# A change to a kernel

A Trainium2 kernel in raw Bass. Each change is traced through the code before it is run; then its result is given, and at the end why.

## The inputs

From the reference program:

~~~python
kernel_name = 'mk_gnn_ffn_d1_gnn_r8_321a0a'
~~~

The reference program's inputs, by name, type and shape:

~~~text
x: float32 [6250, 512]
src: int32 [106250]
dst: int32 [106250]
L0_gnn_W_self: float32 [512, 512]
L0_gnn_b_self: float32 [512]
L0_gnn_W_neigh: float32 [512, 512]
L0_gnn_gamma: float32 [512]
L0_gnn_beta: float32 [512]
L0_gnn_alpha: float32 []
L0_ffn_gate_weight: float32 [16, 512]
L0_ffn_w1: float32 [16, 256, 512]
L0_ffn_w2: float32 [16, 512, 256]
~~~

## The kernel

This version passes the check below. Parts that the changes do not touch are left out, as marked.

~~~python
import concourse.bass as bass
from concourse import mybir
from contextlib import ExitStack
P = 128
N, D, EXPERTS, FF = 6250, 512, 16, 256
EDGES = 106250
CHUNKS = D // P
TILES = -(-N // P)
TAIL = N - (TILES - 1) * P
# ... lines 10 to 22 stand in the diff
DUMMY = EXPERTS * CAP
SCALE = 1024.0
# ... lines 25 to 31 stand in the diff
    return CREDIT - ring + i + 1
def masks(q, n):
    return HALF * q + n
class Count:
    def __init__(self, eng, sem, start):
        self.eng, self.sem, self.start, self.n = eng, sem, start, 0
    def link(self, ins):
        ins.then_inc(self.sem, 1)
        self.n += 1
        self.eng.wait_ge(self.sem, self.start + self.n)
class Part:
    def __init__(self, q, par, n=HALF, rows=P):
        self.q, self.par, self.n, self.rows = q, par, n, rows
    def tile(self, b):
        return HALF * self.q + b
def build(nc, x, src, dst, w_self, b_self, w_neigh, gamma, beta, alpha, gate_t, w1_t, w2_t, out):
    f32, f16, bf16, i32 = mybir.dt.float32, mybir.dt.float16, mybir.dt.bfloat16, mybir.dt.int32
    ALU = mybir.AluOpType
    ACT = mybir.ActivationFunctionType
    X = mybir.AxisListType.X
    ds = bass.ds
    ctx = ExitStack()
    with ctx:
        def sem(name):
            return ctx.enter_context(nc.semaphore(name))
        def sems(name, n):
            return [sem(f"{name}{i}") for i in range(n)]
        def sb(name, shape, dt=f32):
            return ctx.enter_context(nc.sbuf_tensor(name, shape, dt))
        table = nc.dram_tensor("table", [N, 2 * D], f16).ap()
        self_d = nc.dram_tensor("self_d", [TILES * P, D], f32).ap()
        bucket = nc.dram_tensor("bucket", [DUMMY + P, 2 * D], f16).ap()
        w1_parts = nc.dram_tensor("w1_parts", [EXPERTS * P, CHUNKS * 2 * FF], f16).ap()
# ... lines 65 to 72 left out
        ident = sb("ident", [P, P])
        identh = sb("identh", [P, P], f16)
        identb = sb("identb", [P, P], bf16)
        ones = sb("ones", [P, P])
        before = sb("before", [P, EXPERTS + 1])
        before16 = sb("before16", [P, P], bf16)
        ones16 = sb("ones16", [P, P], bf16)
# ... lines 80 to 86 stand in the diff
        nmr = sb("nmr", [P, TILES])
        inv = sb("inv", [P, TILES])
        first = sb("first", [P, TILES, EXPERTS], bf16)
        second = sb("second", [P, TILES, EXPERTS], bf16)
        top = sb("top", [P, 2, TILES])
        stats = sb("stats", [P, UNROLL, 6])
        mv = sb("mv", [P, 2 * UNROLL, 2])
# ... lines 94 to 101 left out
        WORK = 18320
        work = sb("work", [P, WORK])
        place = [0]
        def cut(words, start=None):
            if start is not None:
                place[0] = start
            a = place[0]
            place[0] += words
            assert place[0] <= WORK, place[0]
            return work[:, a:a + words]
# ... lines 112 to 142 stand in the diff
        wst = cut((2 * D + EXPERTS) * CHUNKS, RAW_AT)
# ... lines 144 to 150 stand in the diff
        stage = cut(CHUNKS * FF).rearrange("p (c n) -> p c n", c=CHUNKS)
        staged = cut(CHUNKS * FF).bitcast(f16).rearrange("p (c a n) -> p c a n", c=CHUNKS, a=2)
        assert place[0] <= RAW_AT + (2 * D + EXPERTS) * CHUNKS
        D_AT = WORK - 11130
        scaled = cut(2 * D, D_AT).rearrange("p (b n) -> p b n", b=2)
        aggt = cut(2 * D).bitcast(f16).rearrange("p (b a c n) -> p b a c n", b=2, a=2, c=CHUNKS)
        sbuf = cut(2 * D).rearrange("p (b n) -> p b n", b=2)
# ... lines 158 to 167 left out
        row = cut(4 * HALF).bitcast(i32).rearrange("p (h k b) -> p h k b", h=2, k=2)
# ... lines 169 to 194 left out
        after = old[:, STACKED:STACKED + 4 * 448].bitcast(f32)
# ... lines 196 to 200 left out
        mean, y16 = spare[:, 0:FF], spare[:, FF:FF + D]
        ps = ctx.enter_context(nc.psum_tensor("ps", [P, 8, 512], f32))
        def bank16(b, dt=f16):
            return ps[:, b, :].bitcast(dt)
# ... lines 205 to 217 stand in the diff
        d_stat, d_hn, d_gm, d_bt, d_pr, d_lk, d_x1 = [sem(f"d_{n}") for n in ("stat", "hn", "gm", "bt", "pr", "lk", "x1")]
        d_x2, d_x2l, d_t2, d_xt = [sem(f"d_{n}") for n in ("x2", "x2l", "t2", "xt")]
        d_lg, d_mask, d_pos, d_row = [sem(f"d_{n}") for n in ("lg", "mask", "pos", "row")]
        d_sc1, d_sc2 = sems("d_sc1", HALF), sems("d_sc2", HALF)
        e_w1 = sem("e_w1")
        e_cnt, e_n, e_base, e_reach, e_list, e_done, e_fill = [sem(f"e_{n}") for n in
                                                               ("cnt", "n", "base", "reach", "list", "done", "fill")]
        f_x = sems("f_x", RING)
        f_t, f_xt, f_mm, f_hid, f_hot, f_acc, f_end = [sem(f"f_{n}") for n in
                                                      ("t", "xt", "mm", "hid", "hot", "acc", "end")]
        g_w2 = sems("g_w2", 4)
        g_mean, g_tr, g_trs, g_diag, g_y, g_ys, g_rep, g_yst = [sem(f"g_{n}") for n in
                                                               ("mean", "tr", "trs", "diag", "y", "ys", "rep", "yst")]
        g_ex, g_exd, g_soft, g_mixw, g_rt, g_rts, g_o, g_x, g_out = [sem(f"g_{n}") for n in
                                                                     ("ex", "exd", "soft", "mixw", "rt", "rts", "o", "x", "out")]
        v_link, r_link, k_link, p_link, q_link = sem("v_link"), sem("r_link"), sem("k_link"), sem("p_link"), sem("q_link")
# ... lines 234 to 250 left out
        def beside(eng, body):
            with eng.Fori(0, EXPERTS) as it:
                body(it, P, "max")
            with eng.Fori(EXPERTS, 2 * EXPERTS) as it:
                body(it, P, "split")
            with eng.Fori(2 * EXPERTS, TILES - 1) as it:
                body(it, P, None)
# ... lines 258 to 280 stand in the diff
                sp.dma_start(xin[0:rows, b, :], x[ds(i * P, rows), :]).then_inc(a_x[b], 16)
            def store_table(it, b, rows):
                i = UNROLL * it + b
                sp.wait_ge(a_lo, ready(i))
                sp.dma_start(table[ds(i * P, rows), :], tb[0:rows, b, :]).then_inc(a_st[b], 16)
            for b in range(UNROLL):
# ... lines 287 to 291 left out
            for b, (to, what) in enumerate(first_use):
                sp.dma_start(to, what).then_inc(a_st[b], 16)
            sp.dma_start(wn[:, :, :], w_neigh.rearrange("(c p) n -> p c n", p=P)).then_inc(v_st, 16)
            sp.dma_start(ws[:, 0:2, :], w_self[0:2 * P, :].rearrange("(c p) n -> p c n", p=P)).then_inc(c_ss, 16)
            sp.dma_start(ws[:, 2:4, :], w_self[2 * P:, :].rearrange("(c p) n -> p c n", p=P)).then_inc(c_rs, 16)
            with sp.Fori(0, ROUNDS - 1) as it:
                for b in range(UNROLL):
                    load_x(it + 1, b, P)
                    store_table(it, b, P)
            load_x(ROUNDS, 0, TAIL)
            for b in range(UNROLL):
                store_table(ROUNDS - 1, b, P)
# ... lines 304 to 331 stand in the diff
            def load_w1(lo, hi):
                for e in range(lo, hi):
                    sp.dma_start(w1[:, e, :, :, :].rearrange("p c a n -> p (c a n)"), w1_parts[e * P:(e + 1) * P, :]).then_inc(e_w1, 16)
            def load_d(nxt, cur, prev):
                if nxt:
                    for b in range(nxt.n):
                        i = nxt.tile(b)
                        sp.wait_ge(d_h, reuse(i, 2))
                        sp.dma_start(sbuf[0:nxt.rows, b % 2, :], self_d[ds(i * P, nxt.rows), :]).then_inc(d_s[b % 2], 16)
# ... lines 341 to 363 left out
            for e in range(EXPERTS):
                at = sp.value_load(fillrow[0:1, e:e + 1], min_val=e * CAP, max_val=e * CAP + N)
# ... lines 366 to 368 left out
            with sp.Fori(0, SLOTS // RING) as it:
                for b in range(RING):
                    k = RING * it + b
                    at = sp.value_load(rowk[0:1, ds(k, 1)], min_val=0, max_val=DUMMY)
                    sp.wait_ge(f_t, k + 1)
                    sp.dma_start(xf[:, b, :], bucket[ds(at, P), :]).then_inc(f_x[b], 16)
            sp.wait_ge(f_mm, SLOTS + RING)
            for e in range(EXPERTS):
                sp.dma_start(w2[:, e, :, :], w2_t[e, :, :].rearrange("(c p) n -> p c n", p=P)).then_inc(g_w2[e // 4], 16)
            def store_out(it, n, rows):
                for b in range(n):
                    i = UNROLL * it + b
                    sp.wait_ge(g_x, ready(i))
                    sp.dma_start(out[ds(i * P, rows), :], agg[0:rows, ds(i, 1), 0:D]).then_inc(g_out, 16)
            rounds(sp, store_out)
            sp.wait_ge(g_out, 16 * TILES)
        @block.gpsimd
# ... lines 386 to 397 stand in the diff
            pool.memset(top[:, :, :], 0.0)
            pool.memset(first[:, :, :], 0.0)
            pool.memset(second[:, :, :], 0.0)
            pool.memset(mv[:, :, :], 1.0)
            pool.iota(pick[:, :], pattern=[[-1, EXPERTS]], base=EXPERTS, channel_multiplier=0, **loose)
            pool.iota(ecap[:, :], pattern=[[CAP, EXPERTS]], base=0, channel_multiplier=0, **loose)
            pool.iota(steps49[:, :], pattern=[[P, TILES]], base=0, channel_multiplier=0, **loose)
            ln.link(pool.affine_select(out=ident[:, :], in_=ones[:, :], compare_op=ALU.is_equal, fill=0.0, base=0,
                                       pattern=[[-1, P]], channel_multiplier=1))
            pool.tensor_copy(identh[:, :], ident[:, :])
            pool.tensor_copy(identb[:, :], ident[:, :])
            pool.affine_select(out=before[:, :], in_=ones[:, 0:EXPERTS + 1], compare_op=ALU.is_gt, fill=0.0, base=0,
                               pattern=[[1, EXPERTS + 1]], channel_multiplier=-1)
            pool.affine_select(out=before16[:, :], in_=ones16[:, :], compare_op=ALU.is_gt, fill=0.0, base=0,
                               pattern=[[1, P]], channel_multiplier=-1)
            pool.affine_select(out=shift[:, :], in_=ones[0:EXPERTS, 0:EXPERTS + 1], compare_op=ALU.is_equal, fill=0.0,
                               base=-1, pattern=[[1, EXPERTS + 1]], channel_multiplier=-1).then_inc(s_const, 1)
            pool.memset(zero[:, :], 0.0)
            pool.memset(agg[:, DIRTY:TILES, :], 0.0).then_inc(s_zero, 1)
            for s in (a_lo, d_gm, d_bt, d_x2l):
                pool.sem_inc(s, CREDIT)
            def low(it, n, rows):
                for b in range(n):
                    i = UNROLL * it + b
                    pool.wait_ge(a_norm, ready(i))
                    pool.tensor_tensor(tb[0:rows, b, D:2 * D], xs[0:rows, b % HALF, :], tb[0:rows, b, 0:D],
                                       ALU.subtract).then_inc(a_lo, 1)
            rounds(pool, low)
# ... lines 426 to 437 stand in the diff
                               zero[n * share:(n + 1) * share, :].bitcast(f16)).then_inc(done, 16)
            def route(nxt, cur, prev):
                if nxt:
                    r = slice(0, nxt.rows)
                    for b in range(nxt.n):
                        i = nxt.tile(b)
                        slot = agg[r, ds(i, 1), 0:D]
                        pool.wait_ge(d_hn, ready(i))
                        pool.nop(nofuse=True)
                        pool.tensor_tensor(slot, slot, gammab[r, :].unsqueeze(1), ALU.mult).then_inc(d_gm, 1)
                    for b in range(nxt.n):
                        i = nxt.tile(b)
                        slot = agg[r, ds(i, 1), 0:D]
                        pool.wait_ge(d_gm, ready(i))
                        pool.nop(nofuse=True)
                        pool.tensor_tensor(slot, slot, betab[r, :].unsqueeze(1), ALU.add).then_inc(d_bt, 1)
                if prev:
                    pool.wait_ge(d_row, prev.q + 1)
                    pool.nop(nofuse=True)
                    for b in range(prev.n):
                        for k, done in ((0, d_sc1), (1, d_sc2)):
                            pool.indirect_dma_start(
                                out=bucket[:, :], in_=x2[0:prev.rows, b, :], in_offset=None,
                                out_offset=bass.IndirectOffsetOnAxis(ap=row[0:prev.rows, prev.par, k, b:b + 1], axis=0),
# ... lines 462 to 471 left out
            for k, pickd in enumerate((first, second)):
                last = pool.tensor_tensor(mixw[:, k, :, :], pickd[:, :, :], wide(k), ALU.mult)
# ... lines 474 to 477 left out
        def _(act):
            for s in (a_norm, d_sc, d_hi, d_hn, d_pr, d_x2, d_xt, g_rts):
                act.sem_inc(s, CREDIT)
            act.sem_inc(c_xt, 1)
            act.sem_inc(f_hid, RING)
            def norm(it, n, rows):
                for part in halves(it, n, rows):
                    act.wait_ge(a_stat, part.q + 1)
                    for m in range(part.n):
# ... lines 487 to 490 left out
                        act.activation(xs[0:rows, m, :], xin[0:rows, b, :], ACT.Identity,
                                       bias=gb[0:rows, 0, b:b + 1], scale=gs[0:rows, 0, b:b + 1])
                        act.wait_ge(a_st[b], 16 * (it + 1))
                        act.activation(tb[0:rows, b, 0:D], xin[0:rows, b, :], ACT.Identity,
# ... lines 495 to 512 stand in the diff
            act.activation(gwp[:, 0, :, :], gw[:, :, :], ACT.Copy, scale=wscale[:, 2:3]).then_inc(w_hi, 1)
            act.wait_ge(w_lo, 1)
            beside(act, side)
            act.wait_ge(d_inv, 1)
            def dense(nxt, cur, prev):
                def scale(b):
                    i, r = nxt.tile(b), slice(0, nxt.rows)
                    act.wait_ge(d_t, reuse(i, 2))
                    act.nop(nofuse=True)
                    act.activation(scaled[r, b % 2, :].unsqueeze(1), agg[r, ds(i, 1), 0:D], ACT.Copy,
                                   scale=inv[r, ds(i, 1)]).then_inc(d_sc, 1)
                def high(b):
                    i = nxt.tile(b)
                    act.wait_ge(d_t, ready(i))
# ... lines 527 to 529 left out
                def leaky(b):
                    i, r = cur.tile(b), slice(0, cur.rows)
                    slot = agg[r, ds(i, 1), 0:D]
# ... lines 533 to 551 left out
                if nxt:
                    act.wait_ge(d_stat, nxt.q + 1)
                    act.nop(nofuse=True)
                    for b in range(nxt.n):
                        i, r, c = nxt.tile(b), slice(0, nxt.rows), b
                        slot = agg[r, ds(i, 1), 0:D]
                        act.activation(slot, slot, ACT.Identity, bias=gb[r, nxt.par, c:c + 1],
                                       scale=gs[r, nxt.par, c:c + 1]).then_inc(d_hn, 1)
                if cur:
# ... lines 561 to 564 left out
                    def norm2(b):
# ... lines 566 to 570 left out
                        slot = agg[r, ds(i, 1), 0:D]
# ... lines 572 to 589 left out
            with act.Fori(0, SLOTS // RING) as it:
                for b in range(RING):
                    k = RING * it + b
                    act.wait_ge(f_mm, RING + k + 1)
                    act.wait_ge(f_acc, k + 1)
                    act.activation(hid[:, b, :], ps[:, 3 + b, 0:FF], ACT.Silu, scale=wscale[:, 7:8]).then_inc(f_hid, 1)
            act.wait_ge(g_tr, 1)
            act.copy(es2[:, 0:2 * EXPERTS], ps[:, 7, 0:2 * EXPERTS]).then_inc(g_trs, 1)
            def mix(it, n, rows):
                for b in range(n):
                    i = UNROLL * it + b
                    act.wait_ge(g_rt, ready(i))
                    act.wait_ge(g_o, reuse(i, 2))
                    act.copy(mixt[:, b % 2, 0:rows], ps[:, 1 + b % 2, 0:rows]).then_inc(g_rts, 1)
            rounds(act, mix)
        @block.tensor
# ... lines 606 to 612 stand in the diff
            pe.sem_inc(f_t, RING)
            pe.sem_inc(f_acc, RING)
# ... lines 615 to 636 stand in the diff
                pe.wait_ge(w_diag, turns)
                pe.matmul(ps[:, 6, 256:256 + 2 * n], ones[0:n, :], wpow[0:n, 4:4 + 2 * n], start=True, stop=True).then_inc(w_bc, 1)
            powers(3, wmax[:, 0:3], 1)
            pe.wait_ge(b_done, 1)
            def split_mm(to, left, right, n):
                last = None
                for c in range(n):
                    for a, w in ((0, 0), (0, 1), (1, 0)):
                        last = pe.matmul(to, left(a, c), right(w, c), start=c == 0 and a == 0 and w == 0,
                                         stop=c == n - 1 and a == 1)
# ... lines 647 to 662 stand in the diff
                for k in range(2 * CHUNKS):
                    last = pe.transpose(bank16(4)[:, k * P:k * P + rows], cxp[0:rows, k * P:(k + 1) * P], identh[0:rows, 0:rows])
                last.then_inc(c_t, 1)
            def side_project(i, rows):
                pe.wait_ge(c_xt, i + 2)
# ... lines 668 to 679 stand in the diff
                body(it, P, "max")
            powers(1, wmax[:, 2:3], 2)
            with pe.Fori(EXPERTS, TILES - 1) as it:
                body(it, P, None)
# ... lines 684 to 689 stand in the diff
                    i, r = nxt.tile(b), nxt.rows
                    pe.wait_ge(d_sc, ready(i))
                    pe.wait_ge(d_lo, reuse(i, 2))
                    for c in range(CHUNKS):
                        last = pe.transpose(ps[:, b % 2, c * P:c * P + r], scaled[0:r, b % 2, c * P:(c + 1) * P],
                                            ident[0:r, 0:r])
                    last.then_inc(d_t, 1)
                def project(b):
                    i, r = nxt.tile(b), nxt.rows
                    pe.wait_ge(d_lo, ready(i))
# ... lines 700 to 702 left out
                def turn_x2(b):
# ... lines 704 to 706 left out
                    for k in range(2 * CHUNKS):
                        last = pe.transpose(bank16(4 + b % 2)[:, k * P:k * P + r], x2[0:r, b, k * P:(k + 1) * P],
                                            identh[0:r, 0:r])
                    last.then_inc(d_t2, 1)
                def gate(b):
                    i, r = cur.tile(b), cur.rows
                    pe.wait_ge(d_xt, ready(i))
                    at = (cur.par * HALF + b) * EXPERTS
# ... lines 715 to 747 left out
            def turn(it, b):
# ... lines 749 to 781 left out
            for c in range(FF // P):
                last = pe.transpose(ps[:, 7, c * EXPERTS:(c + 1) * EXPERTS], mean[0:EXPERTS, c * P:(c + 1) * P],
# ... lines 784 to 786 left out
            for e in range(EXPERTS):
                if e % 4 == 0:
                    pe.wait_ge(g_w2[e // 4], 16 * 4)
                for c in range(FF // P):
                    last = pe.matmul(ps[0:EXPERTS, 0, :], diag[:, c, e, :], w2[:, e, c, :],
# ... lines 792 to 815 left out
        def _(dve):
            for s in (d_lo, d_h, d_lk, d_x1, g_x):
                dve.sem_inc(s, CREDIT)
            dve.sem_inc(c_sum, 2)
            dve.sem_inc(c_s, 1)
            dve.sem_inc(v_max, 1)
            dve.sem_inc(v_lo, 1)
# ... lines 823 to 857 stand in the diff
            MAGIC = 0x5f3759df
            CHAIN = 12
            def rstd_chain(ln, cols):
                v, g, f = var[:, 0:cols], guess[:, 0:cols], fix[:, 0:cols]
                ln.link(dve.tensor_scalar(f.bitcast(i32), v.bitcast(i32), 1, None, ALU.logical_shift_right))
                ln.link(dve.tensor_scalar(g.bitcast(i32), f.bitcast(i32), -1.0, float(MAGIC), ALU.mult, ALU.add))
                for _ in range(3):
# ... lines 865 to 868 left out
            def norm_a(it, n, rows):
                for part in halves(it, n, rows):
                    ln = Count(dve, v_link, count + part.q * A_LINKS)
                    r, c0 = slice(0, rows), part.par * HALF
                    for m in range(part.n):
                        b = c0 + m
                        dve.wait_ge(a_x[b], 16 * (it + 1))
                        last = dve.bn_stats(stats[r, m, :], xin[r, b, :])
                    ln.link(last)
                    dve.nop(nofuse=True)
                    for m in range(part.n):
                        last = dve.bn_aggr(mv[r, m, :], stats[r, m, :])
# ... lines 881 to 883 left out
                    at = ds(part.q * HALF, part.n)
# ... lines 885 to 910 left out
            for b in range(UNROLL):
                dve.wait_ge(a_st[b], 16)
# ... lines 913 to 915 left out
            dve.tensor_reduce(wmax[:, 2:3], flat(gw[:, :, :]), X, ALU.max, apply_absolute_value=True).then_inc(w_max, 1)
# ... lines 917 to 919 left out
            for k, (raw, parts) in enumerate(((ws, wsp), (wn, wnp), (gw, gwp))):
                last = dve.scalar_tensor_tensor(parts[:, 1, :, :], raw[:, :, :], wscale[:, k:k + 1], parts[:, 0, :, :],
                                                ALU.mult, ALU.subtract)
            last.then_inc(w_lo, 1)
            count += ln.n
# ... lines 925 to 967 stand in the diff
            dve.wait_ge(v_max, EXPERTS + 1)
            dve.tensor_reduce(wmax[:, 2:3], wmax[:, 3:3 + EXPERTS], X, ALU.max).then_inc(w_max, 1)
            powers(ln, 1, 3, 2)
            count += ln.n
            with dve.Fori(EXPERTS, 2 * EXPERTS) as it:
                body(it, P, "split")
            with dve.Fori(2 * EXPERTS, TILES - 1) as it:
                body(it, P, None)
# ... lines 976 to 981 stand in the diff
            ln = Count(dve, v_link, count)
            ln.link(dve.memset(run[:, 0, :], 0.0))
            ln.link(dve.tensor_scalar(inv[:, :], agg[:, :, D], 1.0, None, ALU.max))
# ... lines 985 to 987 left out
            def dense(nxt, cur, prev):
                def low(b):
                    i, r = nxt.tile(b), nxt.rows
                    dve.wait_ge(d_hi, ready(i))
# ... lines 992 to 1005 left out
                def add_residual(b):
                    i, r = cur.tile(b), slice(0, cur.rows)
                    slot = agg[r, ds(i, 1), 0:D]
# ... lines 1009 to 1018 left out
                for b in range(HALF):
# ... lines 1020 to 1025 left out
                    if cur and b < cur.n:
                        last = stats_x1(b)
                    if nxt and 0 < b <= nxt.n - 1:
                        last = stats_h(b - 1)
                if nxt:
                    add_self(nxt.n - 1)
                    last = stats_h(nxt.n - 1)
                if nxt or cur:
# ... lines 1034 to 1038 left out
                    for on, at in ((nxt, 0), (cur, HALF)):
                        if on:
                            for b in range(on.n):
                                last = dve.bn_aggr(mv[0:on.rows, UNROLL + at + b, :], stats[0:on.rows, at + b, :])
# ... lines 1043 to 1205 left out
~~~

## The check

Each version is built for the chip and then run in the instruction-level simulator with its race detector on. The run must end, and the outputs must be finite and agree with the reference within bounds. A version can fail by a data race, a semaphore race, a deadlock, NaN or inf, wrong values, a read of memory that it has not written, or a refusal by the build. The simulator fills memory that was never written with NaN and refuses most reads of bytes that still belong to an earlier tile.

## Change 1, to the kernel above

~~~diff
--- before.py
+++ after.py
@@ -10,13 +10,16 @@
 HALF = 4
 UNROLL = 2 * HALF
 ROUNDS = (TILES - 1) // UNROLL
-EDGE_TILES = -(-EDGES // P)
-EDGE_CHUNKS = -(-EDGE_TILES // P)
-STEPS = EDGE_TILES + TILES
-SHALF = 8
-GRING = 16
-BODY = 2 * SHALF
+GT = 4
+GE_EDGES = GT * P
+GROUPS = -(-EDGES // GE_EDGES)
+GROUP_CHUNKS = -(-GROUPS // P)
+STEPS = GROUPS + TILES
+GRING = 4
+BODY = 4
 STEP_ROUNDS = STEPS // BODY
+STEP_REST = STEPS - BODY * STEP_ROUNDS
+HOTS = BODY
 SLOTS = -(-2 * N // P) + EXPERTS
 RING = 3
 CAP = (TILES + 1) * P
@@ -25,7 +28,7 @@
 TOP = 2.0 ** 13
 EPS = 1e-5
 CREDIT = UNROLL
-assert STEPS % BODY == 0 and TILES == UNROLL * ROUNDS + 1 and SLOTS % RING == 0
+assert STEP_REST <= 2 and STEP_ROUNDS > TILES and TILES == UNROLL * ROUNDS + 1 and SLOTS % RING == 0
 def ready(i):
     return CREDIT + i + 1
 def reuse(i, ring):
@@ -80,7 +83,7 @@
         onesh = sb("onesh", [P, 1], f16)
         shift = sb("shift", [EXPERTS, EXPERTS + 1])
         iota_row = sb("iota_row", [P, P])
-        iota_p = sb("iota_p", [P, EDGE_CHUNKS])
+        iota_p = sb("iota_p", [P, GROUP_CHUNKS])
         pick = sb("pick", [P, EXPERTS])
         ecap = sb("ecap", [P, EXPERTS])
         rstd1 = sb("rstd1", [P, TILES])
@@ -112,31 +115,33 @@
         xin = cut(UNROLL * D, 0).rearrange("p (b n) -> p b n", b=UNROLL)
         xs = cut(HALF * D).rearrange("p (b n) -> p b n", b=HALF)
         tb = cut(UNROLL * D).bitcast(f16).rearrange("p (b n) -> p b n", b=UNROLL)
-        KW = STEPS + BODY
-        idx_all = cut(KW, WORK - 3 * KW).bitcast(i32)
-        dstrel = cut(KW)
-        jrow = cut(KW).bitcast(i32)
+        TABLES = GROUPS * GT + (STEPS + 2) * GT + 3 * STEPS + GROUP_CHUNKS * P
+        idx_all = cut(GROUPS * GT, WORK - TABLES).bitcast(i32)
+        dstrel = cut((STEPS + 2) * GT)
+        jrow, slotrow, readyrow = (cut(STEPS).bitcast(i32) for _ in range(3))
+        finrow = cut(GROUP_CHUNKS * P).bitcast(i32)
         scratch = agg[:, :, :].rearrange("p t n -> p (t n)")
         b_at = [0]
         def cut_b(words):
             b_at[0] += words
             return scratch[:, b_at[0] - words:b_at[0]]
-        srci = cut_b(EDGE_CHUNKS * P).bitcast(i32).rearrange("p (c e) -> p c e", c=EDGE_CHUNKS)
-        dsti = cut_b(EDGE_CHUNKS * P).bitcast(i32).rearrange("p (c e) -> p c e", c=EDGE_CHUNKS)
-        srcf = cut_b(EDGE_CHUNKS * P).rearrange("p (c e) -> p c e", c=EDGE_CHUNKS)
-        dstf = cut_b(EDGE_CHUNKS * P).rearrange("p (c e) -> p c e", c=EDGE_CHUNKS)
-        most = cut_b(EDGE_CHUNKS)
+        srci, dsti = (cut_b(GROUP_CHUNKS * GE_EDGES).bitcast(i32).rearrange("p (c e) -> p c e", c=GROUP_CHUNKS) for _ in range(2))
+        srcf, dstf = (cut_b(GROUP_CHUNKS * GE_EDGES).rearrange("p (c e) -> p c e", c=GROUP_CHUNKS) for _ in range(2))
+        most = cut_b(GROUP_CHUNKS)
         bounds = cut_b(TILES - 1)
-        passed = cut_b(EDGE_CHUNKS * (TILES - 1)).rearrange("p (c j) -> p c j", c=EDGE_CHUNKS)
+        passed = cut_b(GROUP_CHUNKS * (TILES - 1)).rearrange("p (c j) -> p c j", c=GROUP_CHUNKS)
         turn = cut_b(1)
         kvals = cut_b(STEPS)
         later = cut_b(STEPS)
         jall = cut_b(STEPS)
         tall = cut_b(STEPS)
-        hit = cut_b(2 * STEPS).rearrange("p (a k) -> p a k", a=2)
+        tint = cut_b(STEPS).bitcast(i32)
+        hit = cut_b(GROUP_CHUNKS * STEPS).rearrange("p (c k) -> p c k", c=GROUP_CHUNKS)
+        upto = cut_b(GROUP_CHUNKS * STEPS).rearrange("p (c k) -> p c k", c=GROUP_CHUNKS)
+        fin = cut_b(GROUP_CHUNKS)
         DIRTY = -(-b_at[0] // (D + 1))
-        gath = cut(GRING * D, 0).bitcast(f16).rearrange("p (b n) -> p b n", b=GRING)
-        hot = cut(BODY * P // 2).bitcast(f16).rearrange("p (h b n) -> p h b n", h=2, b=SHALF)
+        gath = cut(GRING * GT * D, 0).bitcast(f16).rearrange("p (g w n) -> p g w n", g=GRING, w=GT)
+        hot = cut(HOTS * GT * P // 2).bitcast(f16).rearrange("p (h w n) -> p h w n", h=HOTS, w=GT)
         cxp = cut(D).bitcast(f16)
         RAW_AT = UNROLL * D + HALF * D + UNROLL * D
         assert place[0] <= RAW_AT
@@ -144,7 +149,7 @@
         ws, wn, gw = (wst[:, a * CHUNKS:b * CHUNKS].rearrange("p (c n) -> p c n", c=CHUNKS)
                       for a, b in ((0, D), (D, 2 * D), (2 * D, 2 * D + EXPERTS)))
         bself = cut(D)
-        assert place[0] <= WORK - 3 * KW
+        assert place[0] <= WORK - TABLES
         place[0] = RAW_AT
         cxt = cut(D).bitcast(f16).rearrange("p (a c n) -> p a c n", a=2, c=CHUNKS)
         cs = cut(D)
@@ -205,13 +210,13 @@
         s_const, s_zero, s_edge, s_pad = sem("s_const"), sem("s_zero"), sem("s_edge"), sem("s_pad")
         a_x, a_st = sems("a_x", UNROLL), sems("a_st", UNROLL)
         a_stat, a_norm, a_lo = sem("a_stat"), sem("a_norm"), sem("a_lo")
-        b_cmp, b_cnt, b_later, b_jb, b_hit, b_acc, b_done = [sem(f"b_{n}") for n in
-                                                             ("cmp", "cnt", "later", "jb", "hit", "acc", "done")]
+        b_cmp, b_cnt, b_later, b_jb, b_hit, b_fin, b_idx, b_rel, b_row, b_done = [
+            sem(f"b_{n}") for n in ("cmp", "cnt", "later", "jb", "hit", "fin", "idx", "rel", "row", "done")]
         w_max, w_tr, w_diag, w_bc, w_scale, w_hi, w_lo = [sem(f"w_{n}") for n in
                                                           ("max", "tr", "diag", "bc", "scale", "hi", "lo")]
         v_ld, v_max, v_hi, v_lo, v_st = [sem(f"v_{n}") for n in ("ld", "max", "hi", "lo", "st")]
-        c_g = sems("c_g", GRING)
-        c_step, c_sum, c_hot = sem("c_step"), sem("c_sum"), sem("c_hot")
+        c_g = sems("c_g", GRING * GT)
+        c_step, c_sum, c_hot, c_ready, c_free = [sem(f"c_{n}") for n in ("step", "sum", "hot", "ready", "free")]
         c_xp, c_t, c_xt, c_mm, c_s, c_rs, c_ss = [sem(f"c_{n}") for n in ("xp", "t", "xt", "mm", "s", "rs", "ss")]
         d_s, d_r = sems("d_s", 2), sems("d_r", 2)
         d_inv, d_sc, d_t, d_hi, d_lo, d_mm, d_h = [sem(f"d_{n}") for n in ("inv", "sc", "t", "hi", "lo", "mm", "h")]
@@ -258,23 +263,26 @@
             body(TILES - 1, TAIL, None)
             with eng.Fori(TILES, STEP_ROUNDS) as it:
                 body(it, 0, None)
+            body(STEP_ROUNDS, 0, None, STEP_REST)
         def chunks16(a, rows):
             return a.rearrange("p (a c n) -> p a c n", a=2, c=CHUNKS)[:, :, :, 0:rows]
         block = ctx.enter_context(nc.Block())
         @block.sync
         def _(sp):
-            full = (EDGE_CHUNKS - 1) * P * P
-            rows_left = (EDGES - full) // P
-            rest = EDGES - full - rows_left * P
+            early = (GROUP_CHUNKS - 1) * P * GE_EDGES
+            whole = (EDGES - early) // GE_EDGES
+            half = whole - whole % 16
+            rest = EDGES - early - whole * GE_EDGES
             for a, t in ((src, srci), (dst, dsti)):
-                sp.dma_start(t[:, 0:EDGE_CHUNKS - 1, :],
-                             a[0:full].rearrange("(c p e) -> p c e", p=P, e=P)).then_inc(s_edge, 16)
+                sp.dma_start(t[:, 0:GROUP_CHUNKS - 1, :],
+                             a[0:early].rearrange("(c p e) -> p c e", p=P, e=GE_EDGES)).then_inc(s_edge, 16)
             sp.wait_ge(s_pad, 2)
             for a, t in ((src, srci), (dst, dsti)):
-                sp.dma_start(t[0:rows_left, EDGE_CHUNKS - 1, :],
-                             a[full:full + rows_left * P].rearrange("(p e) -> p e", e=P)).then_inc(s_edge, 16)
-                sp.dma_start(t[rows_left:rows_left + 1, EDGE_CHUNKS - 1, 0:rest],
-                             a[full + rows_left * P:EDGES].rearrange("(p e) -> p e", p=1)).then_inc(s_edge, 16)
+                for lo, hi in ((0, half), (half, whole)):
+                    sp.dma_start(t[lo:hi, GROUP_CHUNKS - 1, :],
+                                 a[early + lo * GE_EDGES:early + hi * GE_EDGES].rearrange("(p e) -> p e", e=GE_EDGES)).then_inc(s_edge, 16)
+                sp.dma_start(t[whole:whole + 1, GROUP_CHUNKS - 1, 0:rest],
+                             a[early + whole * GE_EDGES:EDGES].rearrange("(p e) -> p e", p=1)).then_inc(s_edge, 16)
             def load_x(it, b, rows):
                 i = UNROLL * it + b
                 sp.wait_ge(a_norm, reuse(i, UNROLL))
@@ -304,28 +312,19 @@
             store_table(ROUNDS, 0, TAIL)
             for b in range(UNROLL):
                 sp.wait_ge(a_st[b], 16 * (1 + ROUNDS + (b == 0)))
-            sp.wait_ge(w_lo, 1)
-            def side(it, rows, w1_turn):
-                if w1_turn == "max":
-                    sp.wait_ge(v_max, it + 1)
-                    sp.dma_start(stage[:, :, :], w1_t[:, ds(it * FF, FF)].rearrange("(c p) n -> p c n", p=P)).then_inc(v_ld, 16)
-                elif w1_turn == "split":
-                    sp.wait_ge(v_max, EXPERTS + 1)
-                    sp.wait_ge(v_lo, it - EXPERTS + 1)
-                    sp.dma_start(stage[:, :, :], w1_t[:, ds((it - EXPERTS) * FF, FF)].rearrange("(c p) n -> p c n", p=P)
-                                 ).then_inc(v_ld, 16)
-                if not rows:
-                    return
-                i = it
-                sp.wait_ge(c_t, i + 1)
-                sp.dma_start(cxp[0:rows, :], table[ds(i * P, rows), :]).then_inc(c_xp, 16)
-                if w1_turn == "split":
-                    sp.wait_ge(v_lo, it - EXPERTS + 2)
-                    sp.dma_start(w1_parts[ds((it - EXPERTS) * P, P), :], staged[:, :, :, :].rearrange("p c a n -> p (c a n)")
-                                 ).then_inc(v_st, 16)
-                sp.wait_ge(c_s, i + 2)
-                sp.dma_start(self_d[ds(i * P, rows), :], cs[0:rows, :]).then_inc(c_ss, 16)
-            beside(sp, side)
+            def arrived(g):
+                for w in range(GT):
+                    sp.wait_ge(c_g[g % GRING * GT + w], 16 * (g // GRING + 1))
+                sp.sem_inc(c_ready, 1)
+            sp.wait_ge(b_row, 1)
+            for g in range(GRING - 1):
+                arrived(g)
+            for g in range(GROUPS - GRING + 1):
+                if g < GROUPS - GRING:
+                    at = sp.value_load(finrow[0:1, g:g + 1], min_val=HOTS + 1, max_val=HOTS + STEPS)
+                    sp.wait_ge(c_step, at)
+                    sp.sem_inc(c_free, 1)
+                arrived(g + GRING - 1)
             sp.wait_ge(c_ss, 16 * (TILES + 1))
             sp.wait_ge(v_st, 16 * (EXPERTS + 1))
             sp.wait_ge(d_inv, 1)
@@ -386,12 +385,12 @@
         def _(pool):
             ln = Count(pool, p_link, 0)
             loose = dict(allow_small_or_imprecise_dtypes=True)
-            pool.memset(srci[:, EDGE_CHUNKS - 1, :], 0).then_inc(s_pad, 1)
-            pool.memset(dsti[:, EDGE_CHUNKS - 1, :], -1).then_inc(s_pad, 1)
+            pool.memset(srci[:, GROUP_CHUNKS - 1, :], 0).then_inc(s_pad, 1)
+            pool.memset(dsti[:, GROUP_CHUNKS - 1, :], -1).then_inc(s_pad, 1)
             pool.memset(ones[:, :], 1.0)
             ln.link(pool.memset(ones16[:, :], 1.0))
             pool.iota(iota_row[:, :], pattern=[[1, P]], base=0, channel_multiplier=0, **loose)
-            pool.iota(iota_p[:, :], pattern=[[P, EDGE_CHUNKS]], base=0, channel_multiplier=1, **loose)
+            pool.iota(iota_p[:, :], pattern=[[P, GROUP_CHUNKS]], base=0, channel_multiplier=1, **loose)
             pool.iota(bounds[:, :], pattern=[[P, TILES - 1]], base=P, channel_multiplier=0, **loose)
             pool.iota(kvals[:, :], pattern=[[1, STEPS]], base=0, channel_multiplier=0, **loose).then_inc(s_const, 1)
             pool.memset(onesh[:, :], 1.0)
@@ -426,12 +425,14 @@
             for b in range(UNROLL):
                 pool.wait_ge(a_st[b], 16 * (1 + ROUNDS + (b == 0)))
             pool.wait_ge(b_done, 1)
-            for k in range(STEPS):
-                if k >= GRING:
-                    pool.wait_ge(c_step, BODY + k - GRING + 1)
-                pool.indirect_dma_start(
-                    out=gath[:, k % GRING, :], out_offset=None, in_=table[:, :],
-                    in_offset=bass.IndirectOffsetOnAxis(ap=idx_all[:, k:k + 1], axis=0)).then_inc(c_g[k % GRING], 16)
+            for g in range(GROUPS):
+                if g >= GRING:
+                    pool.wait_ge(c_free, g - GRING + 1)
+                for w in range(GT):
+                    t = GT * g + w
+                    pool.indirect_dma_start(
+                        out=gath[:, g % GRING, w, :], out_offset=None, in_=table[:, :],
+                        in_offset=bass.IndirectOffsetOnAxis(ap=idx_all[:, t:t + 1], axis=0)).then_inc(c_g[g % GRING * GT + w], 16)
             share = P // (2 * HALF)
             for n, done in enumerate(d_sc1 + d_sc2):
                 pool.dma_start(bucket[DUMMY + n * share:DUMMY + (n + 1) * share, :],
@@ -495,18 +496,34 @@
                                        bias=gb[0:rows, 0, b:b + 1], scale=gs[0:rows, 0, b:b + 1]).then_inc(a_norm, 1)
             rounds(act, norm)
             act.wait_ge(b_done, 1)
-            def side(it, rows, w1_turn):
+            def side(it, rows, w1_turn, n=BODY):
+                if w1_turn == "max":
+                    act.wait_ge(v_max, it + 1)
+                    act.dma_start(stage[:, :, :], w1_t[:, ds(it * FF, FF)].rearrange("(c p) n -> p c n", p=P)).then_inc(v_ld, 16)
+                elif w1_turn == "split":
+                    act.wait_ge(v_max, EXPERTS + 1)
+                    act.wait_ge(v_lo, it - EXPERTS + 1)
+                    act.dma_start(stage[:, :, :], w1_t[:, ds((it - EXPERTS) * FF, FF)].rearrange("(c p) n -> p c n", p=P)
+                                  ).then_inc(v_ld, 16)
+                if not rows:
+                    return
+                i = it
+                act.wait_ge(c_t, i + 1)
+                act.dma_start(cxp[0:rows, :], table[ds(i * P, rows), :]).then_inc(c_xp, 16)
                 if w1_turn == "split":
                     act.wait_ge(w_scale, 2)
                     act.wait_ge(v_ld, 16 * (it + 1))
                     act.wait_ge(v_st, 16 * (it - EXPERTS + 1))
                     act.activation(staged[:, :, 0, :], stage[:, :, :], ACT.Copy, scale=wscale[:, 3:4]).then_inc(v_hi, 1)
-                if not rows:
-                    return
-                i = it
                 act.wait_ge(c_t, i + 2)
                 act.wait_ge(c_mm, i + 1)
                 act.copy(cxt[:, :, :, 0:rows], chunks16(bank16(4), rows)).then_inc(c_xt, 1)
+                if w1_turn == "split":
+                    act.wait_ge(v_lo, it - EXPERTS + 2)
+                    act.dma_start(w1_parts[ds((it - EXPERTS) * P, P), :], staged[:, :, :, :].rearrange("p c a n -> p (c a n)")
+                                  ).then_inc(v_st, 16)
+                act.wait_ge(c_s, i + 2)
+                act.dma_start(self_d[ds(i * P, rows), :], cs[0:rows, :]).then_inc(c_ss, 16)
             act.wait_ge(w_scale, 1)
             act.activation(wsp[:, 0, :, :], ws[:, :, :], ACT.Copy, scale=wscale[:, 0:1])
             act.activation(wnp[:, 0, :, :], wn[:, :, :], ACT.Copy, scale=wscale[:, 1:2])
@@ -606,7 +623,7 @@
         def _(pe):
             for s in (d_t, d_mm, d_t2, d_lg, g_rt, g_o):
                 pe.sem_inc(s, CREDIT)
-            pe.sem_inc(c_step, BODY)
+            pe.sem_inc(c_step, HOTS)
             pe.sem_inc(c_t, 1)
             pe.sem_inc(c_mm, 1)
             pe.sem_inc(f_mm, RING)
@@ -615,22 +632,26 @@
             NJ = TILES - 1
             pe.wait_ge(s_const, 2)
             pe.wait_ge(b_cmp, 1)
-            for c in range(EDGE_CHUNKS):
+            for c in range(GROUP_CHUNKS):
                 last = pe.matmul(ps[0:NJ, 6, 0:1], passed[:, c, :], ones[:, 0:1], start=c == 0,
-                                 stop=c == EDGE_CHUNKS - 1)
+                                 stop=c == GROUP_CHUNKS - 1)
             last.then_inc(b_cnt, 1)
+            for c in range(GROUP_CHUNKS):
+                for w in range(GT):
+                    last = pe.transpose(ps[:, c, w * P:(w + 1) * P], srcf[:, c, w * P:(w + 1) * P], ident[:, :])
+            last.then_inc(b_idx, 1)
             pe.wait_ge(b_later, 1)
-            H = STEPS // 2
-            for h in range(2):
-                last = pe.matmul(ps[:, h, 0:H], ones[0:NJ, :], later[0:NJ, h * H:(h + 1) * H], start=True, stop=True)
-            last.then_inc(b_jb, 1)
-            for c in range(EDGE_CHUNKS):
-                pe.wait_ge(b_hit, c + 1)
-                for t, bank in ((srcf, 2), (dstf, 4)):
-                    for h in range(2):
-                        last = pe.matmul(ps[:, bank + h, 0:H], t[:, c, :], hit[:, c % 2, h * H:(h + 1) * H],
-                                         start=c == 0, stop=c == EDGE_CHUNKS - 1)
-                last.then_inc(b_acc, 1)
+            pe.matmul(ps[:, 7, 0:STEPS], ones[0:NJ, :], later[0:NJ, :], start=True, stop=True).then_inc(b_jb, 1)
+            pe.wait_ge(b_hit, 1)
+            for w in range(GT):
+                for c in range(GROUP_CHUNKS):
+                    last = pe.matmul(ps[:, 2 + w, 0:STEPS], dstf[:, c, w * P:(w + 1) * P], hit[:, c, :],
+                                     start=c == 0, stop=c == GROUP_CHUNKS - 1)
+            last.then_inc(b_rel, 1)
+            pe.wait_ge(b_fin, 1)
+            for c in range(GROUP_CHUNKS):
+                last = pe.matmul(ps[0:1, 6, c * P:(c + 1) * P], fin[:, c:c + 1], ident[:, :], start=True, stop=True)
+            last.then_inc(b_row, 1)
             def powers(n, cols, turns):
                 pe.wait_ge(w_max, turns)
                 pe.transpose(ps[0:n, 6, 0:P], cols, ident[:, :]).then_inc(w_tr, 1)
@@ -647,16 +668,20 @@
                 return last
             def step(it, s):
                 k = BODY * it + s
-                b, h = s % SHALF, s // SHALF
                 r = 2 * (s % 2)
-                if b == 0:
-                    pe.wait_ge(c_hot, 2 * it + h + 1)
-                pe.wait_ge(c_g[s], 16 * (it + 1))
+                at = pe.value_load(slotrow[0:1, ds(k, 1)], min_val=0, max_val=GRING - 1)
+                here = pe.value_load(readyrow[0:1, ds(k, 1)], min_val=1, max_val=GROUPS)
+                pe.wait_ge(c_hot, k + 1)
                 pe.wait_ge(c_sum, k + 1)
-                oh = hot[:, h, b, :]
-                pe.matmul(ps[:, r, :], oh, gath[:, s, 0:D], start=True, stop=False)
-                pe.matmul(ps[:, r, :], oh, gath[:, s, D:2 * D], start=False, stop=True)
-                pe.matmul(ps[:, r + 1, 0:1], oh, onesh[:, :], start=True, stop=True).then_inc(c_step, 1)
+                pe.wait_ge(c_ready, here)
+                for w in range(GT):
+                    oh = hot[:, s, w, :]
+                    for half in range(2):
+                        pe.matmul(ps[:, r, :].unsqueeze(1), oh, gath[:, ds(at, 1), w, half * D:(half + 1) * D],
+                                  start=w == 0 and half == 0, stop=w == GT - 1 and half == 1)
+                for w in range(GT):
+                    last = pe.matmul(ps[:, r + 1, 0:1], hot[:, s, w, :], onesh[:, :], start=w == 0, stop=w == GT - 1)
+                last.then_inc(c_step, 1)
             def side_turn(i, rows):
                 pe.wait_ge(c_xp, 16 * (i + 1))
                 pe.wait_ge(c_xt, i + 1)
@@ -668,12 +693,12 @@
                 pe.wait_ge(c_s, i + 1)
                 split_mm(ps[0:rows, 5, :], lambda a, c: cxt[:, a, c, 0:rows], lambda w, c: wsp[:, w, c, :],
                          CHUNKS).then_inc(c_mm, 1)
-            def body(it, rows, w1_turn):
-                for s in range(BODY):
+            def body(it, rows, w1_turn, n=BODY):
+                for s in range(n):
                     step(it, s)
-                    if rows and s == 5:
+                    if rows and s == 1:
                         side_turn(it, rows)
-                    if rows and s == 10:
+                    if rows and s == 2:
                         side_project(it, rows)
             pe.wait_ge(w_lo, 1)
             with pe.Fori(0, EXPERTS) as it:
@@ -684,6 +709,7 @@
             body(TILES - 1, TAIL, None)
             with pe.Fori(TILES, STEP_ROUNDS) as it:
                 body(it, 0, None)
+            body(STEP_ROUNDS, 0, None, STEP_REST)
             pe.wait_ge(d_inv, 1)
             def dense(nxt, cur, prev):
                 def turn_agg(b):
@@ -823,35 +849,45 @@
             dve.sem_inc(f_xt, RING)
             ln = Count(dve, v_link, 0)
             NJ = TILES - 1
-            dve.wait_ge(s_edge, 16 * 6)
+            dve.wait_ge(s_edge, 16 * 8)
             dve.tensor_copy(srcf[:, :, :], srci[:, :, :])
             ln.link(dve.tensor_copy(dstf[:, :, :], dsti[:, :, :]))
             ln.link(dve.tensor_reduce(most[:, :], dstf[:, :, :], X, ALU.max))
             dve.wait_ge(s_const, 1)
-            ln.link(dve.tensor_scalar(turn[:, :], iota_p[:, EDGE_CHUNKS - 1:EDGE_CHUNKS], float(EDGE_TILES), 1e6,
-                                      ALU.is_ge, ALU.mult))
-            ln.link(dve.tensor_tensor(most[:, EDGE_CHUNKS - 1:EDGE_CHUNKS], most[:, EDGE_CHUNKS - 1:EDGE_CHUNKS],
-                                      turn[:, :], ALU.add))
-            dve.tensor_tensor(passed[:, :, :], bounds[:, :].unsqueeze(1).to_broadcast([P, EDGE_CHUNKS, NJ]),
-                              most[:, :].unsqueeze(2).to_broadcast([P, EDGE_CHUNKS, NJ]), ALU.is_gt).then_inc(b_cmp, 1)
+            LASTC = slice(GROUP_CHUNKS - 1, GROUP_CHUNKS)
+            ln.link(dve.tensor_scalar(turn[:, :], iota_p[:, LASTC], float(GROUPS), 1e6, ALU.is_ge, ALU.mult))
+            ln.link(dve.tensor_tensor(most[:, LASTC], most[:, LASTC], turn[:, :], ALU.add))
+            dve.tensor_tensor(passed[:, :, :], bounds[:, :].unsqueeze(1).to_broadcast([P, GROUP_CHUNKS, NJ]),
+                              most[:, :].unsqueeze(2).to_broadcast([P, GROUP_CHUNKS, NJ]), ALU.is_gt).then_inc(b_cmp, 1)
             dve.wait_ge(b_cnt, 1)
             ln.link(dve.tensor_tensor(turn[0:NJ, :], ps[0:NJ, 6, 0:1], iota_p[0:NJ, 0:1], ALU.add))
             dve.tensor_scalar(later[0:NJ, :], kvals[0:NJ, :], turn[0:NJ, :], None, ALU.is_gt).then_inc(b_later, 1)
+            dve.wait_ge(b_idx, 1)
+            for c in range(GROUP_CHUNKS):
+                n = min(P, GROUPS - c * P)
+                dve.tensor_copy(idx_all[:, c * GE_EDGES:c * GE_EDGES + n * GT].rearrange("p (g w) -> p w g", w=GT),
+                                ps[:, c, :].rearrange("p (w g) -> p w g", w=GT)[:, :, 0:n])
             dve.wait_ge(b_jb, 1)
-            H = STEPS // 2
-            jsplit = jall[:, :].rearrange("p (h k) -> p h k", h=2)
-            ln.link(dve.tensor_copy(jsplit, ps[:, 0:2, 0:H]))
-            dve.tensor_copy(jrow[0:1, 0:STEPS], jall[0:1, :])
+            ln.link(dve.tensor_copy(jall[:, :], ps[:, 7, 0:STEPS]))
+            dve.tensor_copy(jrow[0:1, :], jall[0:1, :])
             ln.link(dve.tensor_tensor(tall[:, :], kvals[:, :], jall[:, :], ALU.subtract))
-            for c in range(EDGE_CHUNKS):
-                if c >= 2:
-                    dve.wait_ge(b_acc, c - 1)
-                dve.tensor_scalar(hit[:, c % 2, :], tall[:, :], iota_p[:, c:c + 1], None, ALU.is_equal).then_inc(b_hit, 1)
-            dve.wait_ge(b_acc, EDGE_CHUNKS)
-            dve.memset(dstrel[:, STEPS:KW], 0.0)
-            dve.tensor_copy(idx_all[:, 0:STEPS].rearrange("p (h k) -> p h k", h=2), ps[:, 2:4, 0:H])
-            ln.link(dve.scalar_tensor_tensor(dstrel[:, 0:STEPS].rearrange("p (h k) -> p h k", h=2), jsplit, -float(P),
-                                             ps[:, 4:6, 0:H], ALU.mult, ALU.add))
+            for c in range(GROUP_CHUNKS):
+                last = dve.tensor_scalar(hit[:, c, :], tall[:, :], iota_p[:, c:c + 1], None, ALU.is_equal)
+            last.then_inc(b_hit, 1)
+            for c in range(GROUP_CHUNKS):
+                last = dve.tensor_scalar(upto[:, c, :], tall[:, :], iota_p[:, c:c + 1], None, ALU.is_le)
+            ln.link(last)
+            dve.tensor_reduce(fin[:, :], upto[:, :, :], X, ALU.add).then_inc(b_fin, 1)
+            ln.link(dve.tensor_copy(tint[0:1, :], tall[0:1, :]))
+            dve.tensor_scalar(slotrow[0:1, :], tint[0:1, :], GRING - 1, None, ALU.bitwise_and)
+            dve.tensor_scalar(readyrow[0:1, :], tall[0:1, :], float(GROUPS - 1), 1.0, ALU.min, ALU.add)
+            dve.memset(dstrel[:, STEPS * GT:(STEPS + 2) * GT], 0.0)
+            dve.wait_ge(b_rel, 1)
+            ln.link(dve.scalar_tensor_tensor(dstrel[:, 0:STEPS * GT].rearrange("p (k w) -> p w k", w=GT),
+                                             jall[:, :].unsqueeze(1).to_broadcast([P, GT, STEPS]), -float(P),
+                                             ps[:, 2:2 + GT, 0:STEPS], ALU.mult, ALU.add))
+            dve.wait_ge(b_row, 1)
+            ln.link(dve.tensor_scalar(finrow[0:1, :], ps[0:1, 6, 0:GROUP_CHUNKS * P], float(HOTS), None, ALU.add))
             dve.memset(agg[:, 0:DIRTY, :], 0.0).then_inc(b_done, 1)
             count = ln.n
             dve.wait_ge(s_const, 2)
@@ -925,43 +961,43 @@
             dve.wait_ge(s_zero, 1)
             for b in range(UNROLL):
                 dve.wait_ge(a_st[b], 16 * (1 + ROUNDS + (b == 0)))
-            def one_hots(q, h):
-                dve.wait_ge(c_step, SHALF * q + SHALF)
-                dve.tensor_tensor(hot[:, h, :, :], iota_row[:, :].unsqueeze(1).to_broadcast([P, SHALF, P]),
-                                  dstrel[:, ds(SHALF * q, SHALF)].unsqueeze(2).to_broadcast([P, SHALF, P]),
+            def one_hots(k, slot):
+                dve.wait_ge(c_step, k + 1)
+                dve.tensor_tensor(hot[:, slot, :, :], iota_row[:, :].unsqueeze(1).to_broadcast([P, GT, P]),
+                                  dstrel[:, ds(GT * k, GT)].unsqueeze(2).to_broadcast([P, GT, P]),
                                   ALU.is_equal).then_inc(c_hot, 1)
             def add_step(it, s):
                 k = BODY * it + s
                 j = dve.value_load(jrow[0:1, ds(k, 1)], min_val=0, max_val=TILES - 1)
-                dve.wait_ge(c_step, BODY + k + 1)
+                dve.wait_ge(c_step, HOTS + k + 1)
                 dve.wait_ge(c_sum, 2 + k)
                 r = 2 * (s % 2)
                 dve.tensor_tensor(agg[:, ds(j, 1), :], agg[:, ds(j, 1), :],
                                   ps[:, r:r + 2, :].rearrange("p a n -> p (a n)")[:, 0:D + 1].unsqueeze(1),
                                   ALU.add).then_inc(c_sum, 1)
             def side(it, rows, w1_turn, s):
-                if w1_turn == "max" and s == 6:
+                if w1_turn == "max" and s == 2:
                     dve.wait_ge(v_ld, 16 * (it + 1))
                     dve.tensor_reduce(wmax[:, ds(it + 3, 1)], flat(stage[:, :, :]), X, ALU.max,
                                       apply_absolute_value=True).then_inc(v_max, 1)
-                if w1_turn == "split" and s == 6:
+                if w1_turn == "split" and s == 2:
                     dve.wait_ge(v_hi, it - EXPERTS + 1)
                     dve.scalar_tensor_tensor(staged[:, :, 1, :], stage[:, :, :], wscale[:, 3:4], staged[:, :, 0, :],
                                              ALU.mult, ALU.subtract).then_inc(v_lo, 1)
                 i = it
-                if rows and s == 13:
+                if rows and s == 3:
                     dve.wait_ge(c_mm, i + 2)
                     dve.wait_ge(c_ss, 16 * (i + 1))
                     dve.scalar_tensor_tensor(cs[0:rows, :], ps[0:rows, 5, :], wscale[0:rows, 4:5], bself[0:rows, :],
                                              ALU.mult, ALU.add).then_inc(c_s, 1)
-            def body(it, rows, w1_turn):
-                one_hots(2 * it + 1, 1)
-                for s in range(BODY):
+            def body(it, rows, w1_turn, n=BODY):
+                for s in range(n):
+                    if n == BODY:
+                        one_hots(BODY * it + s + 2, (s + 2) % HOTS)
                     add_step(it, s)
-                    if s == SHALF - 1:
-                        one_hots(2 * it + 2, 0)
                     side(it, rows, w1_turn, s)
             one_hots(0, 0)
+            one_hots(1, 1)
             with dve.Fori(0, EXPERTS) as it:
                 body(it, P, "max")
             ln = Count(dve, v_link, count)
@@ -976,6 +1012,7 @@
             body(TILES - 1, TAIL, None)
             with dve.Fori(TILES, STEP_ROUNDS) as it:
                 body(it, 0, None)
+            body(STEP_ROUNDS, 0, None, STEP_REST)
             dve.wait_ge(c_sum, 2 + STEPS)
             dve.wait_ge(c_ss, 16 * (TILES + 1))
             dve.wait_ge(v_st, 16 * (EXPERTS + 1))
~~~

### Trace

1. The hunks, in order.
- Constants: `GT=4`, `GE_EDGES=512`, `GROUPS`, `GROUP_CHUNKS`, `GRING=4`, `BODY=4`, `HOTS=4`, `STEP_REST`.
- Buffers: `iota_p`, the work tables, scratch in `agg`, `gath`, `hot`.
- Semaphores: `b_fin`, `b_idx`, `b_rel`, `b_row`, `c_ready`, `c_free`; `c_g` stays 16 long.
- `beside`: a rest round.
- Sync: edge loads in eight DMAs; `side` removed; `arrived`/`c_free` added.
- Pool: four gathers per group, gated by `c_free`.
- ACT: `side` now issues the `stage`, `cxp`, `w1_parts` and `self_d` DMAs.
- PE: index transposes in banks 0-1, step count in bank 7, banks 2-5 for `dstf`, bank 6 for `fin`; the new `step`.
- DVE: the new tables, `one_hots`, `add_step`, and the places of `side`.

2. Constants. GROUPS = ceil(106250/512) = 208, chunks 2, STEPS = 257, STEP_ROUNDS = 64, rest 1. The assertion holds: 1 <= 2, 64 > 49, 114 % 3 = 0.

3. Space. TABLES = 832+1036+771+256 = 2895, so the tables start at word 15425. RAW_AT = 4096+2048+4096 = 10240; `wst` ends at 14400 and `bself` at 14912, below 15425. `gath` takes 0..8192, `hot` 8192..9216, `cxp` 9216..9728. Scratch is 6558 words, so DIRTY = 13. All assertions hold.

4. Edge loads. `early` = 65536, `whole` = 79, `half` = 64, `rest` = 266. The DMAs number 2 + 2·3 = 8, matching `s_edge, 16 * 8`. Group 207 is row 79 of chunk 1; the padding is src 0, dst -1.

5. Step table. turn_j = cnt_j + j is strictly increasing, so `tall` moves by 0 or 1 a step. At k = 256, `tall` = 208, a group that is never gathered. Does this read bad memory? `readyrow` is min(208,207)+1 = 208, the slot is 0 and holds group 204, and `iota_p` row 80 of chunk 1 has dst -1, so the one-hot is zero. The values are finite and add nothing.

6. Index copy. The transpose gives edge p of part w and group g at column w·128+g; the copy writes column 4g+w. Chunk 1 has n = 80 and ends at 832. The `dstf` matmul puts part w in bank 2+w with N = 257, below 512. DVE reads each bank only after `b_cnt`, `b_idx`, `b_jb`, `b_rel` or `b_row`; PE is then on another bank, and after `b_row` bank 6 is next written after `w_max`.

7. New operands. `slotrow` comes from the int32 `tint` with bitwise_and 3. `readyrow` and `finrow` are written as int32 from floats. The stt reads one PSUM input and one SBUF input. The Trainium skill's PSUM page allows VectorE at most one PSUM tensor, which this respects.

8. `finrow`. Sync waits on `b_row`, which PE raises before DVE writes `finrow`. Can sync read it too early? `arrived(0)` comes first and needs `c_g`, raised by gathers issued after `pool.wait_ge(b_done, 1)`. `b_done` follows `ln.link(... finrow ...)`, so the link wait orders the load.

9. Gather ring. The loop does free(g), then arrived(g+3). Gather g+4 uses the semaphores of slot g, already waited for by arrived(g). `finrow` for g is 4 + (last step + 1), exactly `c_step` after that step. `c_free` reaches 204, and g = 207 needs 204. `c_ready` reaches 208. The last step of group g needs only g+1 ready, while g+3 groups are ready by then. No cycle appears.

10. One-hots. `one_hots(k)` waits `c_step >= k+1`, which with credit 4 means step k-4 is done; the slot is k%4. First trips: k = 0 and 1 meet the credit. Middle, k = 100: `c_step >= 101`, step 96 done. Last: k = 257 waits for 258 (step 253) and reads columns 1028..1032 of 1036, set by the memset. PE waits `c_sum >= k+1`, so add k-2 is done before its banks are reused.

11. ACT chain. At it = 0: `v_max >= 1` and `c_t >= 1` are met by credits; PE turns at s = 1 after `c_xp`; ACT copies `cxt`; PE projects at s = 2; DVE writes `cs` at s = 3; ACT stores it. At it = 16: `v_max >= 17`, `w_scale >= 2` comes from DVE between the loops, and `v_st >= 16` comes from the `wn` load. `v_lo >= 2` comes from DVE at s = 2, which needs PE step 2, after the turn, whose `cxp` load ACT has already issued. At it = 48 the side is tail only. No deadlock.

12. The waits that left sync with the side work. There, two things stood before the first `cxp` DMA: the loop `sp.wait_ge(a_st[b], 16 * (1 + ROUNDS + (b == 0)))` and `sp.wait_ge(w_lo, 1)`. ACT has `act.wait_ge(w_lo, 1)`. Does it have anything for `a_st`? In `norm` it waits `a_st[b] >= 16 * (it + 1)`. For b = 6, round 5, that is 96: the first-use load and the stores of rounds 0 to 4. The store of tile 46 brings 112, and no printed ACT line waits for that.

13. Do the bytes overlap? `tb` starts at word 6144 with 512 words a slot, so slot 6 is 9216..9728, exactly `cxp`. Sync's `store_table` of tile 46 is a DMA that reads `tb[:, 6, :]`. ACT's first `cxp` DMA, at it = 0, writes there once `c_t >= 1`, a credit.

14. Can another path close it? `w_lo` comes from DVE, whose full `a_st` waits stand after that increment, following `dve.wait_ge(s_zero, 1)`. DVE's earlier loop asks only for 16. `b_done` depends on the edge tables. `w_scale` comes from DVE `powers` with PE; neither shows a wait on final stores. Pool's waits precede its gathers, but ACT's first load depends on no gather. The `low` write of `tb[6]` by Pool for tile 46 is likewise unordered with it. Lines 487-490, 913-915 and 917-919 are not shown. Issuing on different queues gives no order: the DMA page of the Trainium skill says nothing orders DMAs across engines and that only the completion semaphore counts.

15. Is the table read by ACT itself ordered? Tile 0's store is covered by ACT's wait for 32 in round 1. For i >= 1, `c_t >= i+1` implies a PE turn after a step that needed `c_ready`, hence a gather issued after Pool's full `a_st` waits. Only the first `cxp` write is exposed, and only against slot 6.

16. Weighing. Arithmetic, table layouts, credits and rings hold. The fault met first is the unordered write of `cxp` at it = 0 over `tb` slot 6, which the store of tile 46 still reads. Weight scaling lies between them in time, so values may well come out right, but no semaphore orders the accesses, and the race detector is expected to report it. A left-out DVE wait is what could save it.

Verdict before the run: it fails with a data race (chance of passing: 30 in 100).

### Result

The version failed with a data race.

~~~text
RaceCondition: Single-core race (core 0)
WRITE(work) without proper synchronization with prior op READ(work) which is Pool instruction #76, but this WRITE is only synchronized with Pool instructions through #74. The current op is SDMA packets on HWDGE queue of Activation (qActDynamicHW) engines 0,1,2,3,4,5,6,7,8,9,10,11,12,13,14,15 (#1 on engine 0).
Prior Instruction I-4355 :  PL TensorTensor wait:S[a_norm]>=R[Pool_tmp_4352] out=[dt.float16@work_set+18944:[[36640, 128], [1, 512]]] in=[dt.float32@work_set+5120:[[18320, 128], [1, 512]], dt.float16@work_set+18432:[[36640, 128], [1, 512]]] op=AluOpType.subtract  update:S[a_lo]++1
Current Instruction I-7562 : ACT DMACopy out=[dt.float16@work_set+18432:[[36640, 128], [1, 1024]], R64[Activation_bcreg0_lo:Activation_bcreg0_hi]] in=[dt.float16@table_set:R[Activation_tmp_7560][[1024, 128], [1, 1024]], R64[Activation_bcreg0_lo:Activation_bcreg0_hi]] queue=qActDynamicHW mode=Copy oob_is_err=True cce_op=AluOpType.bypass single_packet=False ant_dge_precooked=True  update:S[c_xp]+=16
~~~

## Trying a fix

Steps 12 to 14 found it. I-7562 is the `cxp` load at float16 offset 18432, word 9216, slot 6 of `tb`; I-4355 is Pool's `low`, reading there as #76 while ACT is ordered only through #74. ACT must wait for the final `a_st` counts.

~~~diff
--- before.py
+++ after.py
@@ -530,4 +530,6 @@
             act.activation(gwp[:, 0, :, :], gw[:, :, :], ACT.Copy, scale=wscale[:, 2:3]).then_inc(w_hi, 1)
             act.wait_ge(w_lo, 1)
+            for b in range(UNROLL):
+                act.wait_ge(a_st[b], 16 * (1 + ROUNDS + (b == 0)))
             beside(act, side)
             act.wait_ge(d_inv, 1)
~~~

Each final table store follows its `a_lo` wait, so the full `a_st` counts order both Pool's `low` and the store's read before the first `cxp` load. The counts, 128 for slot 0 and 112 for the others, are those that Pool and DVE already await. The stores need nothing from ACT after `norm`, so no cycle appears. A second fault may still hide in the new step tables or in left-out lines, but the printed orders hold. Chance of passing: 80 in 100.

The patched version passed the check.

The passing run confirms the order; the patched version was not run on a chip. The patch cures the fault and keeps ACT's DMA issue. It gives up only the overlap of ACT's side work with the final table stores, which sync's side work did not have before either. `cxp` covers slot 6 alone, so the waits on the other seven slots are wider than this overlap needs.

## Why change 1 failed

Engines are ordered only through semaphores, as the Trainium skill's architecture page has it, and `c_t >= 1` on the first trip is a credit. Before the change, sync's full `a_st` waits stood ahead of its side loads and protected `tb`. A chip could corrupt tile 46's table rows if Pool or the store ran late, and a late `low` could also overwrite half of what was just loaded into `cxp`; this was not run on a chip.

The trace in hindsight. The trace's verdict of a data race was right. Steps 12 to 14 decided it, and they hold.

Step 16 led with the store of tile 46; the message names the read of Pool's `low` instead, whose write step 14 had noted as "likewise unordered". The patched version orders both.

Step 14 rested partly on left-out lines, and the result settles that none of them orders Pool #76. The message's "through #74" likely means the subtract of slot 4, reached by an ACT wait on `xs` reuse in a left-out line. The passing run also clears, for the simulator, the rings, tables and ACT chain of steps 5 to 11.

To carry over. When DMA issue moves to another engine, list every wait that stood before it on the old engine, and check that the new engine either holds each wait that guards the source or the destination's earlier tenant, or gets the same order in another way, such as through another semaphore; a wait that a starting credit already meets does not give that order.
